# A change to a kernel

A Trainium2 kernel in Tile. Each change is traced through the code before it is run; then its result is given, and at the end why.

## The inputs

From the reference program:

~~~python
kernel_name = 'mk_cond_resid_d2_seqx_r2_135c8f'
~~~

The reference program's inputs, by name, type and shape:

~~~text
x: float32 [64, 128, 2048]
itok_B_0_15: int32 [64]
itok_B_78_3631: int32 [64]
L0_cond_weights: float32 [16, 128, 128]
L1_cond_log_dt: float32 [128]
L1_cond_C: float32 [128, 64, 2]
L1_cond_log_A_real: float32 [128, 64]
L1_cond_A_imag: float32 [128, 64]
L1_cond_D: float32 [128]
~~~

## The kernel

This version passes the check below. Lines that stand in the diff are not repeated here, as marked.

~~~python
import math
from contextlib import ExitStack
import numpy as np
import concourse.bass as bass
import concourse.tile as tile
from concourse import mybir
from concourse._compat import with_exitstack
from concourse.masks import make_identity
F32 = mybir.dt.float32
I32 = mybir.dt.int32
AF = mybir.ActivationFunctionType
ALU = mybir.AluOpType
PSUM = bass.MemoryType.PSUM
DRAM = bass.MemoryType.DRAM
P = 128
MAGIC = 12582912.0
MAGIC12 = 3072.0
TWO_PI = 6.283185
INV_2PI = 1.0 / (2.0 * math.pi)
INV_2PI_HI = round(INV_2PI * 2**14) / 2**14
INV_2PI_LO = INV_2PI - INV_2PI_HI
# ... lines 22 to 206 stand in the diff
    tc: tile.TileContext,
    x: bass.AP,
    cond: bass.AP,
    length: bass.AP,
    weights: bass.AP,
    log_dt: bass.AP,
    c_in: bass.AP,
    log_a_real: bass.AP,
    a_imag: bass.AP,
    d_in: bass.AP,
# ... lines 217 to 237 stand in the diff
    s0 = ctx.enter_context(tc.tile_pool(name="s0", bufs=6))
    dram = ctx.enter_context(tc.tile_pool(name="dram", bufs=1, space=DRAM))
    psp = ctx.enter_context(tc.tile_pool(name="psp", bufs=1, space=PSUM))
    scr = [dram.tile([P, C, HL], F32, tag=f"scr{s}", name=f"scr{s}") for s in range(NS)]
    kpad = dram.tile([C, KP], F32, tag="kpad", name="kpad")
    carry = dram.tile([NP, P, 2, B], F32, tag="carry", name="carry")
    w1d = dram.tile([S * C, C], F32, tag="w1d", name="w1d")
    rowid = const.tile([P, B], I32, tag="rowid", name="rowid")
    ident = const.tile([P, P], F32, tag="ident", name="ident")
    ptab = const.tile([P, NPAR, NP], F32, tag="ptab", name="ptab")
# ... lines 248 to 258 stand in the diff
        nc.sync.dma_start(xbs[s, n], src.rearrange("b c t -> c b t"))
    def weigh(s, b):
        w1s[s, b] = s0.tile([P, C], F32, tag="w1", name=f"w1_{s}_{b}")
# ... lines 262 to 410 stand in the diff
    NI = NS * NG
    def seg(i):
        return divmod(i, NG)
    def load(i):
        s, g = seg(i)
        xs[i] = big.tile([P, CG, HL], F32, tag="x", name=f"x_{i}")
        nc.sync.dma_start(xs[i], scr[s][:, g * CG : (g + 1) * CG, :])
    def weights_of(i):
        s, g = seg(i)
        tts[i] = s1.tile([P, CG, Q], F32, tag="tt", name=f"tt_{i}")
        row = kpad[g * CG : (g + 1) * CG, :]
        nc.gpsimd.dma_start(tts[i], bass.AP(row.tensor, row.offset, [[1, P], [KP, CG], [1, Q]]))
        pb = psp.tile([P, GP, 2, P], F32, tag="tr", name=f"pb_{i}", bufs=2)
        for d in range(GP):
            pair = g * GP + d
            for part in range(2):
# ... lines 427 to 439 stand in the diff
        first = ss[i][:, :, :, 0, 0, :]
        if s == 0:
            nc.gpsimd.memset(first, 0.0)
        else:
# ... lines 444 to 450 stand in the diff
            for c in range(2):
# ... lines 452 to 458 stand in the diff
        def times(row, new, src, own, d):
            pair = g * GP + d
            factor = ptab[:, row, pair : pair + 1]
            nc.vector.scalar_tensor_tensor(new[:, d, 0:2], src, factor, own[:, d, 0:2], ALU.mult, ALU.add)
        for m in range(max(lo, 1 if s == 0 else 0), min(hi, NQ if s < NS - 1 else NQ - 1)):
            f, k = divmod(m, KK)
            old, own = st[:, :, :, k, f, :], st[:, :, :, k + 1, f, :]
            new = st[:, :, :, 0, 1, :] if m == KK - 1 else own
            for d in range(GP):
                times(LR, new, old[:, d, 0:2], own, d)
                if d == 0:
                    nc.vector.tensor_scalar(old[:, :, 2], old[:, :, 0], -1.0, None, ALU.mult)
            for d in range(GP):
                times(LI, new, old[:, d, 1:3], new, d)
    def carry_on(i):
        s, g = seg(i)
# ... lines 475 to 488 stand in the diff
        pair = g * GP + d
        st = ss[i]
        e = es[pair // TP]
        for k in range(KK):
            for part in range(2):
                for c in range(2):
                    nc.tensor.matmul(
                        ys[i, d][:, c, k, :],
                        st[half[c], d, part, k, :, :].rearrange("p f b -> p (f b)"),
                        e[half[c], pair % TP, part, 0:Q],
                        start=False,
                        stop=(part == 1),
                        skip_group_check=True,
# ... lines 502 to 508 stand in the diff
    def store(i):
        s, g = seg(i)
        for f in range(2):
            t0 = s * SL + f * HL
            nc.sync.dma_start(out[:, g * CG : (g + 1) * CG, t0 : t0 + HL], xs[i][half[f]])
        del xs[i]
# ... lines 515 to 524 stand in the diff
            project(s, b, q, psp.tile([P, BK], F32, tag="tr", name=f"p0_{s}_{b}_{q}", bufs=2))
            done += 1
    def prepare(n):
        nonlocal begun, told
        while begun < min(n + BT * QB, len(pieces)):
            fetch(pieces[begun][0], pieces[begun][1] // BT)
            begun += BT * QB
        while told < min(n, len(pieces)):
            weigh(*pieces[told][:2])
# ... lines 534 to 555 stand in the diff
            scan(i + 1, 0, 2 if seg(i + 1)[0] == 0 else 1)
        for d in range(GP):
            if i >= 0:
                outputs(i, d)
            if nxt and d == 0:
                scan(i + 1, 2, 3) if seg(i + 1)[0] == 0 else scan(i + 1, 1, 2)
        if nxt:
# ... lines 563 to 575 stand in the diff
    "itok_B_78_3631",
    "L0_cond_weights",
    "L1_cond_log_dt",
    "L1_cond_C",
    "L1_cond_log_A_real",
    "L1_cond_A_imag",
    "L1_cond_D",
]
def kernel(**inputs):
    import concourse.bacc as bacc
    from concourse.bass_utils import run_bass_kernel_spmd
    nc = bacc.Bacc("TRN2", target_bir_lowering=False, num_devices=1)
    arrays, args = {}, []
    for name in _INS:
        a = np.ascontiguousarray(inputs[name])
        arrays[f"in_{name}_dram"] = a
        args.append(nc.dram_tensor(f"in_{name}_dram", a.shape, mybir.dt.from_np(a.dtype), kind="ExternalInput").ap())
    shape = arrays["in_x_dram"].shape
    args.append(nc.dram_tensor("out_0_dram", shape, F32, kind="ExternalOutput").ap())
    with tile.TileContext(nc) as tc:
        cond_resid_ssm_kernel(tc, *args)
    r = run_bass_kernel_spmd(nc, [arrays], core_ids=[0])
    return r.results[0]["out_0_dram"]
~~~

## The check

Each version is built for the chip and then run in the instruction-level simulator with its race detector on. The run must end, and the outputs must be finite and agree with the reference within bounds. A version can fail by a data race, a semaphore race, a deadlock, NaN or inf, wrong values, a read of memory that it has not written, or a refusal by the build. The simulator fills memory that was never written with NaN and refuses most reads of bytes that still belong to an earlier tile. Tile gives a tile its slot at its first write; tiles of one tag take their slots in the order in which the code first writes them, while other ready work may be reordered; a deadlock over slots is found when the kernel is built.

## Change 1, to the kernel above

~~~diff
--- before.py
+++ after.py
@@ -22,185 +22,268 @@
 LN2_HI = round(math.log(2.0) * 2**14) / 2**14
 LN2_LO = math.log(2.0) - LN2_HI
 LOG2E = 1.0 / math.log(2.0)
-DRE, FHI, FLO, CR, CI, LR, LI = range(7)
-NPAR = 7
+DRE, FHI, FLO, PHI, AMP, NAMP, LR, LI = range(8)
+NPAR = 8
 Q = 128
-NS = 2
-GP = 2
+SEGS = (1024, 1024)
 TP = 4
-def _frac(nc, t, k):
-    nc.vector.tensor_scalar(k, t, MAGIC, MAGIC, ALU.add, ALU.subtract)
-    nc.vector.tensor_tensor(t, t, k, ALU.subtract)
-def _exp(nc, pool, out, x, n, name):
-    k = pool.tile([P, n], F32, tag=f"{name}_k", name=f"{name}_k")
-    ki = pool.tile([P, n], I32, tag=f"{name}_ki", name=f"{name}_ki")
-    nc.vector.tensor_scalar(x, x, -87.0, 88.0, ALU.max, ALU.min)
-    nc.vector.tensor_scalar(k, x, LOG2E, MAGIC, ALU.mult, ALU.add)
-    nc.vector.tensor_scalar(k, k, MAGIC, None, ALU.subtract)
-    nc.vector.scalar_tensor_tensor(x, k, -LN2_HI, x, ALU.mult, ALU.add)
-    nc.vector.scalar_tensor_tensor(x, k, -LN2_LO, x, ALU.mult, ALU.add)
-    nc.vector.tensor_scalar(out, x, 1.0 / math.factorial(8), 1.0 / math.factorial(7), ALU.mult, ALU.add)
-    for d in range(6, -1, -1):
-        nc.vector.tensor_tensor(out, out, x, ALU.mult)
-        nc.vector.tensor_scalar(out, out, 1.0 / math.factorial(d), None, ALU.add)
-    nc.vector.tensor_scalar(ki, k, 127.0, float(2**23), ALU.add, ALU.mult)
-    nc.vector.tensor_tensor(out, out, ki.bitcast(F32), ALU.mult)
-def _parameters(nc, pool, psp, ptab, wk, ident, log_dt, c_in, log_a_real, a_imag, meanwhile):
-    N = a_imag.shape[1]
-    V = nc.vector
-    def new(name, n=N):
-        return pool.tile([P, n], F32, tag=name, name=name)
-    logs = new("logs", N + 1)
-    nc.scalar.dma_start(logs[:, 0:1], log_dt.rearrange("(h o) -> h o", o=1))
-    nc.scalar.dma_start(logs[:, 1 : N + 1], log_a_real)
-    aim = new("aim")
-    nc.scalar.dma_start(aim, a_imag)
-    cc = pool.tile([P, N, 2], F32, tag="cc", name="cc")
-    nc.scalar.dma_start(cc, c_in)
-    exps = new("exps", N + 1)
-    _exp(nc, pool, exps, logs, N + 1, "xl")
-    dt = exps[:, 0:1]
-    are = new("are")
-    V.tensor_scalar(are, exps[:, 1 : N + 1], -1.0, None, ALU.mult)
-    dre = new("dre")
-    V.tensor_scalar(dre, are, dt, None, ALU.mult)
-    dim = new("dim")
-    V.tensor_scalar(dim, aim, dt, None, ALU.mult)
-    hi, lo, fhi, flo = new("hi"), new("lo"), new("fhi"), new("flo")
-    V.tensor_scalar(lo, dim, 4097.0, None, ALU.mult)
-    V.tensor_tensor(hi, lo, dim, ALU.subtract)
-    V.tensor_tensor(hi, lo, hi, ALU.subtract)
-    V.tensor_tensor(lo, dim, hi, ALU.subtract)
-    V.tensor_scalar(fhi, dim, INV_2PI, MAGIC12, ALU.mult, ALU.add)
-    V.tensor_scalar(fhi, fhi, MAGIC12, None, ALU.subtract)
-    V.scalar_tensor_tensor(flo, hi, INV_2PI_HI, fhi, ALU.mult, ALU.subtract)
-    V.scalar_tensor_tensor(flo, lo, INV_2PI_HI, flo, ALU.mult, ALU.add)
-    V.scalar_tensor_tensor(flo, dim, INV_2PI_LO, flo, ALU.mult, ALU.add)
-    turns = pool.tile([P, 2, 2, N], F32, tag="turns", name="turns")
-    tk = pool.tile([P, 2, 2, N], F32, tag="tk", name="tk")
-    for i, steps in enumerate((1.0, float(Q))):
-        t, k = turns[:, i, 0, :], tk[:, i, 0, :]
-        V.tensor_scalar(t, fhi, steps, None, ALU.mult)
-        _frac(nc, t, k)
-        V.scalar_tensor_tensor(t, flo, steps, t, ALU.mult, ALU.add)
-        _frac(nc, t, k)
-        V.tensor_scalar(turns[:, i, 1, :], t, 0.25, None, ALU.add)
-        _frac(nc, turns[:, i, 1, :], tk[:, i, 1, :])
-    trig = pool.tile([P, 2, 2, N], F32, tag="trig", name="trig")
-    half = new("half")
-    meanwhile()
-    nc.scalar.activation(trig, turns, AF.Sin, scale=TWO_PI)
-    nc.scalar.activation(half, turns[:, 0, 0, :], AF.Sin, scale=TWO_PI / 2)
-    x, em = new("x"), new("em")
-    V.tensor_scalar(x, dre, -32.0, 1.0 / 64, ALU.max, ALU.mult)
-    V.tensor_scalar(em, x, 1.0 / math.factorial(9), 1.0 / math.factorial(8), ALU.mult, ALU.add)
+ATAN = [
+    c / (4 * math.pi)
+    for c in (
+        0.9999993329,
+        -0.3332985605,
+        0.1994653599,
+        -0.1390853351,
+        0.0964200441,
+        -0.0559098861,
+        0.0218612288,
+        -0.0040540580,
+    )
+]
+def _weave(*chains):
+    chains = list(chains)
+    while chains:
+        for chain in list(chains):
+            if chain in chains and next(chain, chain) is chain:
+                chains = [c for c in chains if c is not chain]
+            yield
+def _exp(V, out, x, k, ki):
+    V.tensor_scalar(x, x, -87.0, 88.0, ALU.max, ALU.min)
+    yield
+    V.tensor_scalar(k, x, LOG2E, MAGIC, ALU.mult, ALU.add)
+    yield
+    V.tensor_scalar(k, k, MAGIC, None, ALU.subtract)
+    yield
+    V.scalar_tensor_tensor(x, k, -LN2_HI, x, ALU.mult, ALU.add)
+    yield
+    V.scalar_tensor_tensor(x, k, -LN2_LO, x, ALU.mult, ALU.add)
+    yield
+    V.tensor_scalar(out, x, 1.0 / math.factorial(8), None, ALU.mult)
+    yield
+    V.tensor_scalar(ki, k, 127.0, float(2**23), ALU.add, ALU.mult)
     for d in range(7, 0, -1):
-        V.tensor_tensor(em, em, x, ALU.mult)
-        V.tensor_scalar(em, em, 1.0 / math.factorial(d), None, ALU.add)
-    V.tensor_tensor(em, em, x, ALU.mult)
-    for _ in range(6):
-        V.scalar_tensor_tensor(em, em, 2.0, em, ALU.add, ALU.mult)
-    zr, zi, tmp = new("zr"), new("zi"), new("tmp")
-    V.tensor_tensor(zr, em, trig[:, 0, 1, :], ALU.mult)
-    V.tensor_tensor(half, half, half, ALU.mult)
-    V.scalar_tensor_tensor(zr, half, -2.0, zr, ALU.mult, ALU.add)
-    V.scalar_tensor_tensor(zi, em, 1.0, trig[:, 0, 0, :], ALU.add, ALU.mult)
-    cr, ci = cc[:, :, 0], cc[:, :, 1]
-    nr, ni = new("nr"), new("ni")
-    V.tensor_tensor(nr, cr, zr, ALU.mult)
-    V.tensor_tensor(tmp, ci, zi, ALU.mult)
-    V.tensor_tensor(nr, nr, tmp, ALU.subtract)
-    V.tensor_tensor(ni, cr, zi, ALU.mult)
-    V.tensor_tensor(tmp, ci, zr, ALU.mult)
-    V.tensor_tensor(ni, ni, tmp, ALU.add)
-    big, ar, ai, den = new("big"), new("ar"), new("ai"), new("den")
-    V.tensor_scalar(big, aim, -1.0, None, ALU.mult)
-    V.tensor_tensor(big, big, aim, ALU.max)
-    V.scalar_tensor_tensor(big, are, -1.0, big, ALU.mult, ALU.max)
-    V.reciprocal(big, big)
-    V.tensor_tensor(ar, are, big, ALU.mult)
-    V.tensor_tensor(ai, aim, big, ALU.mult)
-    V.tensor_tensor(den, ar, ar, ALU.mult)
-    V.tensor_tensor(tmp, ai, ai, ALU.mult)
-    V.tensor_tensor(den, den, tmp, ALU.add)
-    V.reciprocal(den, den)
-    V.tensor_tensor(den, den, big, ALU.mult)
-    gr, gi = new("gr"), new("gi")
-    V.tensor_tensor(gr, nr, ar, ALU.mult)
-    V.tensor_tensor(tmp, ni, ai, ALU.mult)
-    V.tensor_tensor(gr, gr, tmp, ALU.add)
-    V.tensor_tensor(gr, gr, den, ALU.mult)
-    V.tensor_tensor(gi, ni, ar, ALU.mult)
-    V.tensor_tensor(tmp, nr, ai, ALU.mult)
-    V.tensor_tensor(gi, gi, tmp, ALU.subtract)
-    V.tensor_tensor(gi, gi, den, ALU.mult)
-    x2, s, r, i2, p, q = new("x2"), new("s"), new("r"), new("i2"), new("p"), new("q")
-    def root(y, x):
-        nc.scalar.activation(y, x, AF.Sqrt)
-        V.tensor_scalar(y, y, 1e-20, None, ALU.max)
-        V.reciprocal(tmp, y)
-        V.tensor_tensor(tmp, tmp, x, ALU.mult)
-        V.tensor_tensor(y, y, tmp, ALU.add)
-        V.tensor_scalar(y, y, 0.5, None, ALU.mult)
-    V.scalar_tensor_tensor(s, gr, -1.0, gr, ALU.mult, ALU.max)
-    V.scalar_tensor_tensor(p, gi, -1.0, gi, ALU.mult, ALU.max)
-    V.tensor_tensor(s, s, p, ALU.max)
-    V.tensor_scalar(s, s, 1e-30, None, ALU.max)
-    V.reciprocal(x2, s)
-    V.tensor_tensor(r, gr, x2, ALU.mult)
-    V.tensor_tensor(i2, gi, x2, ALU.mult)
-    V.tensor_scalar(s, s, 2.0, None, ALU.mult)
-    V.tensor_tensor(p, r, r, ALU.mult)
-    V.tensor_tensor(q, i2, i2, ALU.mult)
-    V.tensor_tensor(p, p, q, ALU.add)
-    root(q, p)
-    V.scalar_tensor_tensor(p, r, -1.0, r, ALU.mult, ALU.max)
-    V.tensor_tensor(x2, q, p, ALU.add)
-    V.tensor_scalar(x2, x2, 0.5, None, ALU.mult)
-    root(p, x2)
-    V.reciprocal(q, p)
-    V.scalar_tensor_tensor(q, q, 0.5, i2, ALU.mult, ALU.mult)
-    root(x2, s)
-    V.tensor_tensor(p, p, x2, ALU.mult)
-    V.tensor_tensor(q, q, x2, ALU.mult)
-    c1r, c1i = new("c1r"), new("c1i")
-    V.tensor_scalar(r, r, 0.0, None, ALU.is_lt)
-    V.tensor_tensor(tmp, q, p, ALU.subtract)
-    V.tensor_tensor(tmp, tmp, r, ALU.mult)
-    V.tensor_tensor(c1r, p, tmp, ALU.add)
-    V.tensor_tensor(c1i, q, tmp, ALU.subtract)
-    mag = pool.tile([P, N], F32, tag="mag2", name="mag2")
-    arg = pool.tile([P, N], F32, tag="arg2", name="arg2")
-    V.tensor_scalar(arg, dre, float(Q), None, ALU.mult)
-    _exp(nc, pool, mag, arg, N, "xm")
-    lr, li = new("lr"), new("li")
-    V.tensor_tensor(lr, mag, trig[:, 1, 1, :], ALU.mult)
-    V.tensor_tensor(li, mag, trig[:, 1, 0, :], ALU.mult)
-    rows = pool.tile([P, NPAR, 2, N], F32, tag="rows", name="rows")
-    for row, src, scale in (
-        (DRE, dre, 1.0),
-        (FHI, fhi, 1.0),
-        (FLO, flo, 1.0),
-        (CR, c1r, 1.0),
-        (CI, c1i, 1.0),
-        (LR, lr, 1.0),
-        (LI, li, 1.0),
-    ):
+        V.scalar_tensor_tensor(out, out, 1.0 / math.factorial(d), x, ALU.add, ALU.mult)
+        yield
+    V.scalar_tensor_tensor(out, out, 1.0, ki.bitcast(F32), ALU.add, ALU.mult)
+    yield
+class _Parameters:
+    def __init__(self, nc, pool, psp, ptab, wk, ident, log_dt, c_in, log_a_real, a_imag):
+        self.nc, self.V, self.psp, self.ptab, self.wk, self.ident = nc, nc.vector, psp, ptab, wk, ident
+        N = self.N = a_imag.shape[1]
+        self.pool = pool
+        self.logs = self.new("logs", N + 1)
+        nc.scalar.dma_start(self.logs[:, 0:1], log_dt.rearrange("(h o) -> h o", o=1))
+        nc.scalar.dma_start(self.logs[:, 1 : N + 1], log_a_real)
+        self.aim = self.new("aim")
+        nc.scalar.dma_start(self.aim, a_imag)
+        self.cc = pool.tile([P, N, 2], F32, tag="cc", name="cc")
+        nc.scalar.dma_start(self.cc, c_in)
+        self.exps = self.new("exps", N + 1)
+        self.dre, self.dim = self.new("dre"), self.new("dim")
+        self.fhi, self.flo = self.new("fhi"), self.new("flo")
+        self.turns = pool.tile([P, 2, 2, N], F32, tag="turns", name="turns")
+        self.trig = pool.tile([P, 2, 2, N], F32, tag="trig", name="trig")
+        self.half = self.new("half")
+        self.em, self.mag, self.den = self.new("em"), self.new("mag"), self.new("den")
+        self.ar, self.ai = self.new("ar"), self.new("ai")
+        self.gr, self.gi = self.new("gr"), self.new("gi")
+        self.phi = pool.tile([P, 2, N], F32, tag="phi", name="phi")
+        self.turn1 = pool.tile([P, 2, N], F32, tag="turn1", name="turn1")
+    def new(self, name, n=None, dtype=F32):
+        return self.pool.tile([P, n or self.N], dtype, tag=name, name=name)
+    def rates(self):
+        N, V = self.N, self.V
+        yield from _exp(V, self.exps, self.logs, self.new("xl_k", N + 1), self.new("xl_ki", N + 1, I32))
+        dt = self.exps[:, 0:1]
+        V.tensor_scalar(self.dim, self.aim, dt, None, ALU.mult)
+        yield
+        V.tensor_scalar(self.dre, self.exps[:, 1 : N + 1], dt, -1.0, ALU.mult, ALU.mult)
+        yield
+    def frequencies(self):
+        V, dim, fhi, flo, turns = self.V, self.dim, self.fhi, self.flo, self.turns
+        hi, lo = self.new("hi"), self.new("lo")
+        tk = self.pool.tile([P, 2, self.N], F32, tag="tk", name="tk")
+        V.tensor_scalar(lo, dim, 4097.0, None, ALU.mult)
+        yield
+        V.tensor_scalar(fhi, dim, INV_2PI, MAGIC12, ALU.mult, ALU.add)
+        V.tensor_tensor(hi, lo, dim, ALU.subtract)
+        yield
+        V.tensor_scalar(fhi, fhi, MAGIC12, None, ALU.subtract)
+        V.tensor_tensor(hi, lo, hi, ALU.subtract)
+        yield
+        V.tensor_scalar(turns[:, 0, 0, :], fhi, 1.0, None, ALU.mult)
+        V.tensor_scalar(turns[:, 0, 1, :], fhi, float(Q), None, ALU.mult)
+        V.tensor_tensor(lo, dim, hi, ALU.subtract)
+        yield
+        V.scalar_tensor_tensor(flo, hi, INV_2PI_HI, fhi, ALU.mult, ALU.subtract)
+        V.tensor_scalar(tk, turns[:, 0], MAGIC, MAGIC, ALU.add, ALU.subtract)
+        yield
+        V.scalar_tensor_tensor(flo, lo, INV_2PI_HI, flo, ALU.mult, ALU.add)
+        V.tensor_tensor(turns[:, 0], turns[:, 0], tk, ALU.subtract)
+        yield
+        V.scalar_tensor_tensor(flo, dim, INV_2PI_LO, flo, ALU.mult, ALU.add)
+        yield
+        for i, steps in enumerate((1.0, float(Q))):
+            V.scalar_tensor_tensor(turns[:, 0, i, :], flo, steps, turns[:, 0, i, :], ALU.mult, ALU.add)
+        yield
+        V.tensor_scalar(tk, turns[:, 0], MAGIC, MAGIC, ALU.add, ALU.subtract)
+        yield
+        V.tensor_tensor(turns[:, 0], turns[:, 0], tk, ALU.subtract)
+        yield
+        V.tensor_scalar(turns[:, 1], turns[:, 0], 0.25, None, ALU.add)
+        yield
+        V.tensor_scalar(tk, turns[:, 1], MAGIC, MAGIC, ALU.add, ALU.subtract)
+        yield
+        V.tensor_tensor(turns[:, 1], turns[:, 1], tk, ALU.subtract)
+        yield
+    def sines(self):
+        self.nc.scalar.activation(self.trig, self.turns, AF.Sin, scale=TWO_PI)
+        self.nc.scalar.activation(self.half, self.turns[:, 0, 0, :], AF.Sin, scale=TWO_PI / 2)
+    def decays(self):
+        V, x, em = self.V, self.new("x"), self.em
+        V.tensor_scalar(x, self.dre, -32.0, 1.0 / 64, ALU.max, ALU.mult)
+        yield
+        V.tensor_scalar(em, x, 1.0 / math.factorial(9), None, ALU.mult)
+        yield
+        for d in range(8, 0, -1):
+            V.scalar_tensor_tensor(em, em, 1.0 / math.factorial(d), x, ALU.add, ALU.mult)
+            yield
+        for _ in range(6):
+            V.scalar_tensor_tensor(em, em, 2.0, em, ALU.add, ALU.mult)
+            yield
+    def inverse(self):
+        V, are, aim = self.V, self.exps[:, 1 : self.N + 1], self.aim
+        big, tmp, ar, ai, den = self.new("big"), self.new("tmp0"), self.ar, self.ai, self.den
+        V.scalar_tensor_tensor(big, aim, -1.0, aim, ALU.mult, ALU.max)
+        yield
+        V.tensor_tensor(big, big, are, ALU.max)
+        yield
+        V.reciprocal(big, big)
+        yield
+        V.scalar_tensor_tensor(ar, are, -1.0, big, ALU.mult, ALU.mult)
+        V.tensor_tensor(ai, aim, big, ALU.mult)
+        yield
+        V.tensor_tensor(den, ar, ar, ALU.mult)
+        V.tensor_tensor(tmp, ai, ai, ALU.mult)
+        yield
+        V.tensor_tensor(den, den, tmp, ALU.add)
+        yield
+        V.reciprocal(den, den)
+        yield
+        V.tensor_tensor(den, den, big, ALU.mult)
+        yield
+    def decay_of_chunk(self):
+        arg = self.new("arg")
+        self.V.tensor_scalar(arg, self.dre, float(Q), None, ALU.mult)
+        yield
+        yield from _exp(self.V, self.mag, arg, self.new("xm_k"), self.new("xm_ki", None, I32))
+    def gains(self):
+        V, trig, half, em = self.V, self.trig, self.half, self.em
+        zr, zi, nr, ni = self.new("zr"), self.new("zi"), self.new("nr"), self.new("ni")
+        t1, t2, gr, gi = self.new("t1"), self.new("t2"), self.gr, self.gi
+        V.tensor_tensor(half, half, half, ALU.mult)
+        V.tensor_tensor(zr, em, trig[:, 1, 0, :], ALU.mult)
+        V.scalar_tensor_tensor(zi, em, 1.0, trig[:, 0, 0, :], ALU.add, ALU.mult)
+        V.scalar_tensor_tensor(zr, half, -2.0, zr, ALU.mult, ALU.add)
+        cr, ci = self.cc[:, :, 0], self.cc[:, :, 1]
+        V.tensor_tensor(t1, ci, zi, ALU.mult)
+        V.tensor_tensor(ni, cr, zi, ALU.mult)
+        V.tensor_tensor(nr, cr, zr, ALU.mult)
+        V.tensor_tensor(t2, ci, zr, ALU.mult)
+        V.tensor_tensor(nr, nr, t1, ALU.subtract)
+        V.tensor_tensor(ni, ni, t2, ALU.add)
+        V.tensor_tensor(gr, nr, self.ar, ALU.mult)
+        V.tensor_tensor(t2, nr, self.ai, ALU.mult)
+        V.tensor_tensor(t1, ni, self.ai, ALU.mult)
+        V.tensor_tensor(gi, ni, self.ar, ALU.mult)
+        V.tensor_tensor(gr, gr, t1, ALU.add)
+        V.tensor_tensor(gi, gi, t2, ALU.subtract)
+        V.tensor_tensor(gr, gr, self.den, ALU.mult)
+        V.tensor_tensor(gi, gi, self.den, ALU.mult)
+        yield
+    def phases(self):
+        V, gr, gi, phi = self.V, self.gr, self.gi, self.phi[:, 0, :]
+        a, b, z, zz = self.new("a"), self.new("b"), self.new("z"), self.new("zz")
+        sw, neg = self.new("sw"), self.new("neg")
+        V.scalar_tensor_tensor(a, gr, -1.0, gr, ALU.mult, ALU.max)
+        V.scalar_tensor_tensor(b, gi, -1.0, gi, ALU.mult, ALU.max)
+        yield
+        V.tensor_tensor(z, a, b, ALU.max)
+        V.tensor_tensor(sw, b, a, ALU.is_gt)
+        yield
+        V.tensor_scalar(z, z, 1e-30, None, ALU.max)
+        V.tensor_tensor(a, a, b, ALU.min)
+        yield
+        V.reciprocal(z, z)
+        yield
+        V.tensor_tensor(z, z, a, ALU.mult)
+        yield
+        V.tensor_tensor(zz, z, z, ALU.mult)
+        V.tensor_scalar(neg, gr, 0.0, None, ALU.is_lt)
+        yield
+        V.tensor_scalar(phi, zz, ATAN[7], None, ALU.mult)
+        yield
+        for d in range(6, 0, -1):
+            V.scalar_tensor_tensor(phi, phi, ATAN[d], zz, ALU.add, ALU.mult)
+            yield
+        V.scalar_tensor_tensor(phi, phi, ATAN[0], z, ALU.add, ALU.mult)
+        yield
+        for mirror, at in ((sw, 0.125), (neg, 0.25)):
+            V.tensor_scalar(a, phi, -2.0, at, ALU.mult, ALU.add)
+            yield
+            V.tensor_tensor(a, a, mirror, ALU.mult)
+            yield
+            V.tensor_tensor(phi, phi, a, ALU.add)
+            yield
+        V.tensor_scalar(a, gi, 0.0, -2.0, ALU.is_lt, ALU.mult)
+        yield
+        V.scalar_tensor_tensor(phi, a, 1.0, phi, ALU.add, ALU.mult)
+        yield
+        V.tensor_scalar(self.phi[:, 1, :], phi, 0.25, None, ALU.add)
+        yield
+    def phase_sines(self):
+        self.nc.scalar.activation(self.turn1, self.phi, AF.Sin, scale=TWO_PI)
+    def sizes(self):
+        V, gr, gi = self.V, self.gr, self.gi
+        sin, cos = self.turn1[:, 0, :], self.turn1[:, 1, :]
+        self.wr, self.wi = self.new("wr"), self.new("wi")
+        p, q, self.amp = self.new("p"), self.new("q"), self.new("amp")
+        V.tensor_tensor(p, sin, sin, ALU.mult)
+        V.tensor_tensor(q, sin, cos, ALU.mult)
+        yield
+        V.tensor_scalar(p, p, -4.0, 2.0, ALU.mult, ALU.add)
+        V.scalar_tensor_tensor(q, q, 4.0, gi, ALU.mult, ALU.mult)
+        yield
+        V.tensor_tensor(p, p, gr, ALU.mult)
+        yield
+        V.tensor_tensor(self.amp, p, q, ALU.add)
+        yield
+        V.tensor_tensor(self.wr, self.amp, cos, ALU.mult)
+        V.scalar_tensor_tensor(self.wi, self.amp, -1.0, sin, ALU.mult, ALU.mult)
+        yield
+    def steps_of_chunk(self):
+        self.lr, self.li = self.new("lr"), self.new("li")
+        self.V.tensor_tensor(self.lr, self.mag, self.trig[:, 1, 1, :], ALU.mult)
+        self.V.tensor_tensor(self.li, self.mag, self.trig[:, 0, 1, :], ALU.mult)
+        yield
+    def spread(self, name, *rows):
+        N, V = self.N, self.V
+        out = self.pool.tile([P, 4, 2, N], F32, tag=name, name=name)
+        for i, (src, scale) in enumerate(rows):
+            V.tensor_scalar(out[:, i], src.unsqueeze(1).to_broadcast([P, 2, N]), scale, None, ALU.mult)
+        return out
+    def lay(self, name, rows, n, to):
+        ps = self.psp.tile([P, 4, P], F32, tag="tr", name=name, bufs=2)
+        for k in range(n):
+            self.nc.tensor.transpose(ps[:, k, :], rows[:, k].rearrange("p a n -> p (a n)"), self.ident)
         for f in range(2):
-            V.tensor_scalar(rows[:, row, f, :], src, scale, None, ALU.mult)
-    for r0 in range(0, NPAR, 4):
-        n = min(4, NPAR - r0)
-        ps = psp.tile([P, 4, P], F32, tag="tr", name=f"ppar_{r0}", bufs=2)
-        for k in range(n):
-            nc.tensor.transpose(ps[:, k, :], rows[:, r0 + k, :, :].rearrange("p a n -> p (a n)"), ident)
-        for f in range(2):
-            lanes = slice(f * N, (f + 1) * N)
-            V.tensor_copy(ptab[lanes, r0 : r0 + n, :], ps[lanes, 0:n, f::2])
-    V.memset(wk, 0.0)
-    for f in range(2):
-        lanes = slice(f * N, (f + 1) * N)
-        V.tensor_copy(wk[lanes, 0, :, f], ptab[lanes, CR, :])
-        V.tensor_scalar(wk[lanes, 1, :, f], ptab[lanes, CI, :], -1.0, None, ALU.mult)
+            lanes = slice(f * self.N, (f + 1) * self.N)
+            got = ps[lanes, 0:n, :].rearrange("p k (j f d) -> p f k j d", f=2, d=2)[:, f]
+            self.V.tensor_copy(to(lanes, f, n), got)
+    def row(self, r0):
+        return lambda lanes, f, n: self.ptab[lanes, r0 : r0 + n, :].rearrange("p k (j d) -> p k j d", d=2)
+    def weight(self, lanes, f, n):
+        return self.wk[lanes, 0:n, :, f].rearrange("p k (j d) -> p k j d", d=2)
 @with_exitstack
 def cond_resid_ssm_kernel(
     ctx: ExitStack,
@@ -217,21 +300,25 @@
     out: bass.AP,
 ):
     nc = tc.nc
+    ctx.enter_context(tc.manual_schedule())
     B, C, L = x.shape
     S = weights.shape[0]
     N = a_imag.shape[1]
-    SL = L // NS
+    NS = len(SEGS)
+    SL = SEGS[0]
     HL = SL // 2
     KK = HL // Q
     NQ = 2 * KK
     BK = 512
     NP = C // 2
+    GP = 8 // KK
     NG = NP // GP
     CG = 2 * GP
     NT = NP // TP
     NE = Q + 1
     KP = 2 * Q
-    assert C == P == Q and B == P // 2 and N == P // 2 and KK * P == BK and TP * Q == BK
+    assert sum(SEGS) == L and set(SEGS) == {SL} and KK == 4
+    assert C == P == Q and B == P // 2 and N == P // 2 and TP * Q == BK
     const = ctx.enter_context(tc.tile_pool(name="const", bufs=1))
     tab = ctx.enter_context(tc.tile_pool(name="tab", bufs=1))
     big = ctx.enter_context(tc.tile_pool(name="big", bufs=9))
@@ -248,11 +335,15 @@
     wk = const.tile([P, 2, NP, 2], F32, tag="wk", name="wk")
     drow = const.tile([2, NP], F32, tag="drow", name="drow")
     quarter = const.tile([P, 1], F32, tag="quarter", name="quarter")
-    nc.vector.memset(quarter, math.pi / 2)
     steps = const.tile([P, NE], F32, tag="steps", name="steps")
     mask = const.tile([P, NS, HL], I32, tag="mask", name="mask")
     xbs, w1s = {}, {}
     BT = 2
+    QB = SL // BK
+    RAW = 8
+    AHEAD = 8
+    WAHEAD = 4
+    w_rows = weights.rearrange("s c d -> (s c) d")
     def fetch(s, n):
         xbs[s, n] = big.tile([P, BT, SL], F32, tag="x", name=f"xb_{s}_{n}")
         src = x[n * BT : (n + 1) * BT, :, s * SL : (s + 1) * SL]
@@ -262,149 +353,184 @@
         nc.gpsimd.indirect_dma_start(
             out=w1s[s, b],
             out_offset=None,
-            in_=w1d,
+            in_=w_rows if s == 0 and b < RAW else w1d,
             in_offset=bass.IndirectOffsetOnAxis(ap=rowid[:, b : b + 1], axis=0),
         )
+    def add_one(b):
+        nc.vector.tensor_tensor(w1s[0, b], w1s[0, b], ident, ALU.add)
     def project(s, b, q, ps):
         n, r = divmod(b, BT)
         own = xbs[s, n][:, r, :]
         cols = slice(q * BK, (q + 1) * BK)
         nc.tensor.matmul(ps, w1s[s, b], own[:, cols], start=True, stop=True)
         nc.scalar.copy(own[:, cols], ps)
-        if q == SL // BK - 1:
+        if q == QB - 1:
             to = scr[s].rearrange("(f b) c t -> b c f t", f=2)[b]
             nc.scalar.dma_start(to, own.rearrange("c (f t) -> c f t", f=2))
             del w1s[s, b]
             if r == BT - 1:
                 del xbs[s, n]
-    AHEAD = 8
-    WARM = 6
-    WAHEAD = 4
     def batch0(b):
         if b % BT == 0 and b // BT + AHEAD < B // BT:
             fetch(0, b // BT + AHEAD)
         if b + WAHEAD < B:
             weigh(0, b + WAHEAD)
         ps = psp.tile([P, 2, BK], F32, tag="y", name=f"p0_0_{b}", bufs=2)
-        for q in range(SL // BK):
+        for q in range(QB):
             project(0, b, q, ps[:, q])
+    V = nc.vector
     with tc.tile_pool(name="setup", bufs=1) as setup:
         ci = setup.tile([P, B], I32, tag="ci", name="ci")
         nc.sync.dma_start(ci, cond.rearrange("(o b) -> o b", o=1).to_broadcast([P, B]))
-        wall = setup.tile([P, S, C], F32, tag="wall", name="wall")
-        nc.sync.dma_start(wall, weights.rearrange("s c d -> c s d"))
-        for n in range(AHEAD):
-            fetch(0, n)
-        make_identity(nc, ident)
+        par = _Parameters(nc, setup, psp, ptab, wk, ident, log_dt, c_in, log_a_real, a_imag)
         chi = setup.tile([P, 1], I32, tag="chi", name="chi")
         chf = setup.tile([P, 1], F32, tag="chf", name="chf")
         nc.gpsimd.iota(chi, [[0, 1]], base=0, channel_multiplier=1)
-        nc.vector.tensor_copy(chf, chi)
+        make_identity(nc, ident)
+        wall = setup.tile([P, S, C], F32, tag="wall", name="wall")
+        for n in range(AHEAD):
+            fetch(0, n)
+            if n == 2:
+                nc.sync.dma_start(wall, weights.rearrange("s c d -> c s d"))
         cf = setup.tile([P, B], F32, tag="cf", name="cf")
         ck = setup.tile([P, B], F32, tag="ck", name="ck")
-        nc.vector.tensor_copy(cf, ci)
-        nc.vector.tensor_scalar(ck, cf, 0.0, float(S), ALU.is_lt, ALU.mult)
-        nc.vector.tensor_tensor(cf, cf, ck, ALU.add)
-        nc.vector.tensor_scalar(cf, cf, 0.0, float(S - 1), ALU.max, ALU.min)
-        nc.vector.tensor_scalar(cf, cf, float(C), chf, ALU.mult, ALU.add)
-        nc.vector.tensor_copy(rowid, cf)
-        nc.vector.tensor_tensor(wall, wall, ident.unsqueeze(1).to_broadcast([P, S, C]), ALU.add)
-        nc.gpsimd.dma_start(w1d.rearrange("(s c) d -> c s d", s=S), wall)
+        V.tensor_copy(chf, chi)
+        V.memset(quarter, math.pi / 2)
+        V.memset(wk, 0.0)
+        zero = setup.tile([P, Q], F32, tag="zero", name="zero")
+        V.memset(zero, 0.0)
+        V.tensor_copy(cf, ci)
+        V.tensor_scalar(ck, cf, 0.0, float(S), ALU.is_lt, ALU.mult)
+        V.tensor_tensor(cf, cf, ck, ALU.add)
+        V.tensor_scalar(cf, cf, 0.0, float(S - 1), ALU.max, ALU.min)
+        V.tensor_scalar(cf, cf, float(C), chf, ALU.mult, ALU.add)
+        V.tensor_copy(rowid, cf)
+        for b in range(WAHEAD):
+            weigh(0, b)
+        li = setup.tile([P, 1], I32, tag="li", name="li")
+        with nc.allow_non_contiguous_dma(reason="128 gains and 64 lengths"):
+            nc.scalar.dma_start(
+                drow.rearrange("c (j d) -> c j d", d=2), d_in.rearrange("(j c d) -> c j d", c=2, d=2)
+            )
+            for f in range(2):
+                nc.scalar.dma_start(li[f * B : (f + 1) * B, :], length.rearrange("(b o) -> b o", o=1))
+        nc.scalar.dma_start(kpad[:, Q:KP], zero)
         stepi = setup.tile([P, NE], I32, tag="stepi", name="stepi")
         ti = setup.tile([P, HL], I32, tag="ti", name="ti")
         nc.gpsimd.iota(stepi, [[-1, NE]], base=Q, channel_multiplier=0)
         nc.gpsimd.iota(ti, [[1, HL]], base=0, channel_multiplier=0)
-        for b in range(WAHEAD):
-            weigh(0, b)
-        li = setup.tile([P, 1], I32, tag="li", name="li")
-        with nc.allow_non_contiguous_dma(reason="128 gains and 64 lengths"):
-            nc.scalar.dma_start(drow, d_in.rearrange("(p c) -> c p", c=2))
-            for f in range(2):
-                nc.scalar.dma_start(li[f * B : (f + 1) * B, :], length.rearrange("(b o) -> b o", o=1))
-        zero = setup.tile([P, Q], F32, tag="zero", name="zero")
-        nc.vector.memset(zero, 0.0)
-        nc.scalar.dma_start(kpad[:, Q:KP], zero)
-        def meanwhile():
-            for b in range(WARM):
-                batch0(b)
-        _parameters(nc, setup, psp, ptab, wk, ident, log_dt, c_in, log_a_real, a_imag, meanwhile)
-        nc.vector.tensor_scalar(drow, drow, 1.0, None, ALU.add)
-        nc.vector.tensor_copy(steps, stepi)
+        def run(chain, n=None):
+            for _ in chain if n is None else zip(range(n), chain):
+                pass
         lf = setup.tile([P, 1], F32, tag="lf", name="lf")
         tf = setup.tile([P, HL], F32, tag="tf", name="tf")
-        nc.vector.tensor_copy(lf, li)
-        nc.vector.tensor_copy(tf, ti)
-        nc.vector.tensor_scalar(tf[B:P], tf[B:P], float(HL), None, ALU.add)
-        for s in range(NS):
-            if s:
-                nc.vector.tensor_scalar(tf, tf, float(SL), None, ALU.add)
-            nc.vector.tensor_scalar(mask[:, s, :], tf, lf, None, ALU.is_lt)
+        def masks():
+            V.tensor_scalar(drow, drow, 1.0, None, ALU.add)
+            V.tensor_copy(lf, li)
+            V.tensor_copy(steps, stepi)
+            yield
+            V.tensor_copy(tf, ti)
+            yield
+            V.tensor_scalar(tf[B:P], tf[B:P], float(HL), None, ALU.add)
+            yield
+            for s in range(NS):
+                if s:
+                    V.tensor_scalar(tf, tf, float(SL), None, ALU.add)
+                    yield
+                V.tensor_scalar(mask[:, s, :], tf, lf, None, ALU.is_lt)
+                yield
+        making = par.rates()
+        for b in range(3):
+            run(making, 5)
+            add_one(b)
+        run(making)
+        freq = par.frequencies()
+        others = _weave(par.decays(), par.decay_of_chunk(), par.inverse())
+        run(_weave(freq, others), 10)
+        add_one(3)
+        batch0(0)
+        batch0(1)
+        run(_weave(freq, others), 12)
+        add_one(4)
+        run(freq)
+        t1 = par.spread("rows1", (par.dre, 1.0), (par.fhi, 1.0), (par.flo, 1.0))
+        add_one(5)
+        batch0(2)
+        batch0(3)
+        par.sines()
+        run(others, 12)
+        par.lay("ppar_1", t1, 3, par.row(DRE))
+        add_one(6)
+        V.tensor_tensor(wall, wall, ident.unsqueeze(1).to_broadcast([P, S, C]), ALU.add)
+        nc.gpsimd.dma_start(w1d.rearrange("(s c) d -> c s d", s=S), wall)
+        add_one(7)
+        batch0(4)
+        run(others)
+        run(par.gains())
+        batch0(5)
+        run(_weave(par.phases(), masks(), par.steps_of_chunk()))
+        batch0(6)
+        batch0(7)
+        par.phase_sines()
+        t2 = par.spread("rows2", (par.phi[:, 0, :], 1.0))
+        batch0(8)
+        par.lay("ppar_2", t2, 1, par.row(PHI))
+        run(par.sizes())
+        t3 = par.spread("rows3", (par.amp, 1.0), (par.amp, -1.0), (par.lr, 1.0), (par.li, 1.0))
+        batch0(9)
+        par.lay("ppar_3", t3, 4, par.row(AMP))
+        t4 = par.spread("rows4", (par.wr, 1.0), (par.wi, 1.0))
+        par.lay("ppar_4", t4, 2, par.weight)
     es = [tab.tile([P, TP, 2, NE], F32, tag=f"e{g}", name=f"e_{g}") for g in range(NT)]
-    def sizes(g):
+    ts, ks = {}, {}
+    def par_of(row, g, i):
+        return ptab[:, row, g * TP + i : g * TP + i + 1]
+    def exps(g):
         for i in range(TP):
-            p = g * TP + i
-            nc.scalar.activation(es[g][:, i, 0, :], steps, AF.Exp, scale=ptab[:, DRE, p : p + 1])
-    def table(g):
-        e = es[g]
-        t = tab.tile([P, 2, TP, NE], F32, tag="t", name=f"t_{g}")
-        k = tab.tile([P, TP, NE], F32, tag="k", name=f"k_{g}")
-        def par(row, i):
-            return ptab[:, row, g * TP + i : g * TP + i + 1]
+            nc.scalar.activation(es[g][:, i, 0, :], steps, AF.Exp, scale=par_of(DRE, g, i))
+    def angles(g):
+        t = ts[g] = tab.tile([P, 2, TP, NE], F32, tag="t", name=f"t_{g}")
+        a, r = t[:, 0], t[:, 1]
         for i in range(TP):
-            nc.vector.tensor_scalar(t[:, 0, i, :], steps, par(FHI, i), None, ALU.mult)
-        yield
-        _frac(nc, t[:, 0], k)
-        yield
+            V.tensor_scalar(a[:, i, :], steps, par_of(FHI, g, i), None, ALU.mult)
+        V.tensor_scalar(r, a, MAGIC, MAGIC, ALU.add, ALU.subtract)
+        V.tensor_tensor(a, a, r, ALU.subtract)
         for i in range(TP):
-            nc.vector.scalar_tensor_tensor(t[:, 0, i, :], steps, par(FLO, i), t[:, 0, i, :], ALU.mult, ALU.add)
-        yield
-        _frac(nc, t[:, 0], k)
-        yield
-        nc.vector.scalar_tensor_tensor(t[:, 1], t[:, 0], -1.0, t[:, 0], ALU.mult, ALU.max)
-        yield
-        nc.scalar.activation(t[:, 0], t[:, 0], AF.Sin, scale=TWO_PI)
-        nc.scalar.activation(t[:, 1], t[:, 1], AF.Sin, bias=quarter, scale=-TWO_PI)
-        yield
-        for f in range(2):
-            nc.vector.tensor_tensor(t[:, f], t[:, f], e[:, :, 0, :], ALU.mult)
-            yield
-        stt = nc.vector.scalar_tensor_tensor
-        for i in range(TP):
-            sin, cos = t[:, 0, i, :], t[:, 1, i, :]
-            nc.vector.tensor_scalar(k[:, i, :], sin, par(CI, i), None, ALU.mult)
-            nc.vector.tensor_scalar(sin, sin, par(CR, i), None, ALU.mult)
-            stt(e[:, i, 0, :], cos, par(CR, i), k[:, i, :], ALU.mult, ALU.subtract)
-            stt(e[:, i, 1, :], cos, par(CI, i), sin, ALU.mult, ALU.add)
-            yield
-        pk = psp.tile([2, TP, Q], F32, tag="tr", name=f"pk_{g}", bufs=2)
+            V.tensor_scalar(r[:, i, :], steps, par_of(FLO, g, i), par_of(PHI, g, i), ALU.mult, ALU.add)
+        V.tensor_tensor(a, a, r, ALU.add)
+        V.tensor_scalar(r, a, MAGIC, MAGIC, ALU.add, ALU.subtract)
+        V.tensor_tensor(a, a, r, ALU.subtract)
+        V.scalar_tensor_tensor(r, a, -1.0, a, ALU.mult, ALU.max)
+    def sines(g):
+        nc.scalar.activation(ts[g][:, 0], ts[g][:, 0], AF.Sin, scale=TWO_PI)
+        nc.scalar.activation(ts[g][:, 1], ts[g][:, 1], AF.Sin, bias=quarter, scale=-TWO_PI)
+    def tables(g):
+        V.tensor_tensor(es[g][:, :, 1, :], ts[g][:, 0], es[g][:, :, 0, :], ALU.mult)
+        V.tensor_tensor(es[g][:, :, 0, :], ts[g][:, 1], es[g][:, :, 0, :], ALU.mult)
+        del ts[g]
+    def lags(g):
+        pk = ks[g] = psp.tile([2, TP, Q], F32, tag="tr", name=f"pk_{g}", bufs=2)
         for i in range(TP):
             for part in range(2):
-                nc.tensor.matmul(
-                    pk[:, i, :], wk[:, part, g * TP + i, :], e[:, i, part, 1:NE], start=(part == 0), stop=(part == 1)
-                )
+                w = wk[:, part, g * TP + i, :]
+                nc.tensor.matmul(pk[:, i, :], w, es[g][:, i, part, 1:NE], start=(part == 0), stop=(part == 1))
+    def keep_lags(g):
         krow = tab.tile([2, TP, Q], F32, tag="krow", name=f"krow_{g}")
-        nc.scalar.copy(krow, pk)
-        yield
+        nc.scalar.copy(krow, ks[g])
+        ks[g] = krow
+    def store_lags(g):
+        krow = ks.pop(g)
         last = krow[:, :, Q - 1]
-        nc.vector.tensor_tensor(last, last, drow[:, g * TP : (g + 1) * TP], ALU.add)
+        V.tensor_tensor(last, last, drow[:, g * TP : (g + 1) * TP], ALU.add)
         h0 = 2 * g * TP
         nc.gpsimd.dma_start(kpad[h0 : h0 + 2 * TP, 0:Q].rearrange("(p c) q -> c p q", c=2), krow)
-        yield
-    def tables():
-        for g in range(NT):
-            yield from table(g)
-    making = tables()
-    def advance(n):
-        for _ in range(n):
-            next(making, None)
-    advance(5)
-    for b in range(WARM, B):
-        batch0(b)
-        if b - WARM < NT // 2:
-            sizes(2 * (b - WARM))
-            sizes(2 * (b - WARM) + 1)
-        else:
-            advance(4)
+    plan = {}
+    for g in range(NT):
+        a = 13 + 5 * g // 2
+        for lag, step in enumerate((angles, sines, tables, lags, keep_lags, store_lags)):
+            plan.setdefault(a + lag, []).append((step, g))
+        early = 10 + g if g < 4 else 12 + 10 * (g // 4) + g % 4 // 2
+        plan.setdefault(early, []).append((exps, g))
     s1 = ctx.enter_context(tc.tile_pool(name="s1", bufs=2))
     xs, us, ss, bts, tts, ys = {}, {}, {}, {}, {}, {}
     half = [slice(0, B), slice(B, P)]
@@ -427,13 +553,16 @@
                 nc.tensor.transpose(pb[:, d, part, :], es[pair // TP][:, pair % TP, part, 1:NE], ident)
         bts[i] = s1.tile([P, GP, 2, P], F32, tag="bt", name=f"bt_{i}")
         nc.scalar.copy(bts[i], pb)
-    def turn(i, c):
-        u = s1.tile([P, KK, P], F32, tag="u", name=f"u_{i}_{c}", bufs=CG + 2)
-        tr = psp.tile([P, KK, P], F32, tag="tr", name=f"tr_{i}_{c}", bufs=2)
+    def channel(n):
+        return n % 2 * 2 + n // 2
+    def turn(i, n):
+        c = channel(n)
+        u = s1.tile([P, KK, P], F32, tag="u", name=f"u_{i}_{n}", bufs=CG + 2)
+        tr = psp.tile([P, KK, P], F32, tag="tr", name=f"tr_{i}_{n}", bufs=2)
         for k in range(KK):
             nc.tensor.transpose(tr[:, k, :], xs[i][:, c, k * Q : (k + 1) * Q], ident)
         nc.scalar.copy(u, tr)
-        us[i, c] = u
+        us[i, n] = u
     def states(i):
         s, g = seg(i)
         ss[i] = s1.tile([P, GP, 3, KK + 1, 2, B], F32, tag="s", name=f"s_{i}", bufs=2)
@@ -444,7 +573,8 @@
             for d in range(GP):
                 nc.gpsimd.dma_start(first[:, d, 0:2], carry[g * GP + d])
     def inputs(i, d):
-        last = seg(i)[0] == NS - 1
+        s, g = seg(i)
+        last = s == NS - 1
         nv = BK - B if last else BK
         for part in range(2):
             v = psp.tile([P, BK], F32, tag="v", name=f"v_{i}_{d}_{part}", bufs=2)
@@ -452,7 +582,8 @@
                 rhs = us[i, 2 * d + c].rearrange("p k r -> p (k r)")
                 nc.tensor.matmul(v[half[c], 0:nv], bts[i][:, d, part, half[c]], rhs[:, 0:nv], start=True, stop=True)
             own = ss[i][:, d, part, 1:, :, :].rearrange("p k f b -> p (k f b)")
-            nc.scalar.activation(own[:, 0:nv], v[:, 0:nv], AF.Copy, scale=(1.0 if part == 0 else -1.0))
+            row = ptab[:, (AMP, NAMP)[part], g * GP + d : g * GP + d + 1]
+            nc.scalar.activation(own[:, 0:nv], v[:, 0:nv], AF.Copy, scale=row)
     def scan(i, lo, hi):
         s, g = seg(i)
         st = ss[i]
@@ -475,14 +606,14 @@
         if s < NS - 1:
             for d in range(GP):
                 nc.gpsimd.dma_start(carry[g * GP + d], ss[i][:, d, 0:2, KK, 1, :])
-    def inside(i, c):
-        if c % 2 == 0:
-            ys[i, c // 2] = psp.tile([P, 2, KK, Q], F32, tag="y", name=f"y_{i}_{c}", bufs=2)
-        y = ys[i, c // 2][:, c % 2]
-        u = us.pop((i, c))
+    def inside(i, n):
+        if n % 2 == 0:
+            ys[i, n // 2] = psp.tile([P, 2, KK, Q], F32, tag="y", name=f"y_{i}_{n}", bufs=2)
+        y = ys[i, n // 2][:, n % 2]
+        u = us.pop((i, n))
         for k in range(KK):
             nc.tensor.matmul(
-                y[:, k, :], u[:, k, :], tts[i][:, c, :], start=(k == 0), stop=False, skip_group_check=True
+                y[:, k, :], u[:, k, :], tts[i][:, n, :], start=(k == 0), stop=False, skip_group_check=True
             )
     def outputs(i, d):
         s, g = seg(i)
@@ -502,7 +633,7 @@
                     )
         keep_k = mask[:, s, :].rearrange("r (k t) -> r k t", k=KK)
         nc.vector.copy_predicated(
-            xs[i][:, 2 * d : 2 * d + 2, :].rearrange("r c (k t) -> r c k t", k=KK),
+            xs[i][:, d::2, :].rearrange("r c (k t) -> r c k t", k=KK),
             keep_k.unsqueeze(1).to_broadcast([P, 2, KK, Q]),
             ys.pop((i, d))[:, :, :, ::-1],
         )
@@ -515,10 +646,10 @@
     SPAN = 28
     QB = SL // BK
     pieces = [(s, b, q) for s in range(1, NS) for b in range(B) for q in range(QB)]
+    FILL = 12
     begun = told = done = 0
     def due(i):
-        s, k = divmod(max(i, 0), NG)
-        return min(len(pieces), s * B * QB + min(B * QB, B * QB * k // SPAN))
+        return min(len(pieces), FILL + (len(pieces) - FILL) * (i + 1) // SPAN)
     def some(n):
         nonlocal begun, told, done
         for s, b, q in pieces[done : done + n]:
@@ -534,22 +665,21 @@
             told += QB
     def iteration(i):
         nxt = i + 1 < NI
-        if i + 2 < NI and i >= 0:
-            load(i + 2)
+        if i + 3 < NI:
+            load(i + 3)
         if nxt:
             weights_of(i + 1)
             states(i + 1)
         prepare(due(i + 1))
         quota = due(i) - done
-        for c in range(CG):
+        for n in range(CG):
             if nxt:
-                turn(i + 1, c)
+                turn(i + 1, n)
             if i >= 0:
-                inside(i, c)
-            some(quota * (c + 1) // CG - quota * c // CG)
+                inside(i, n)
+            some(quota * (n + 1) // CG - quota * n // CG)
         if i >= 0:
             carry_on(i)
-        advance(4)
         if nxt:
             for d in range(GP):
                 inputs(i + 1, d)
@@ -563,13 +693,18 @@
             scan(i + 1, 3 if seg(i + 1)[0] == 0 else 2, NQ)
         if i >= 0:
             store(i)
+    for b in range(10, B):
+        batch0(b)
+        for step, g in plan.get(b, ()):
+            step(g)
+        if b >= 60:
+            prepare(b - 59)
+    prepare(8)
     load(0)
     load(1)
-    iteration(-1)
-    with tc.manual_schedule():
-        for i in range(NI):
-            iteration(i)
-    assert next(making, None) is None
+    some(8)
+    for i in range(-1, NI):
+        iteration(i)
 _INS = [
     "x",
     "itok_B_0_15",
~~~

### Trace

1. The diff, hunk by hunk.
- Constants: rows PHI, AMP, NAMP replace CR, CI; `NPAR = 8`; `SEGS`; `ATAN`.
- `_Parameters`: generator chains; `turns`/`trig` axes swapped; `spread` ([P,4,2,N]); `lay` (PSUM tag "tr", new channel order).
- Head: `tc.manual_schedule()` over the whole kernel; `GP = 8 // KK` = 2.
- `weigh`: raw weights for b < 8, then `add_one`.
- Setup: reordered; `drow` permuted; `batch0(0..9)` interleaved.
- Tables: `ts`, `ks`, `plan`; tag "k" gone; tags "t", "krow" (bufs 1), "tr".
- `turn`, `inputs`, `inside`, `outputs`: `channel(n)`, scale from AMP/NAMP, `d::2`.
- `due`, `load(i + 3)`, `advance` removed; the tail loop calls `prepare` early.

2. Can tag "w1" (bufs 6) run out in segment 0? `batch0(b)` weighs b+4 before projecting b, so five tiles are live. `add_one(b)` precedes `batch0(b)` for every b in 0..7. `add_one(4)` follows `batch0(0)`, which weighs 4; `add_one(5)` follows `batch0(1)`; 6 and 7 follow `batch0(2)`, `batch0(3)`. The first read of `w1d` is `weigh(0, 8)` in `batch0(4)`, traced after `nc.gpsimd.dma_start(w1d..., wall)`. Closed.

3. Does "w1" hold at the tail? `pieces` has 128 entries, two per batch row. At b=60, `prepare(1)` weighs (1,0), `told` = 2; segment 0 has 61..63 live. b=61: nothing. b=62: `prepare(3)` weighs (1,1). `prepare(8)` adds (1,2), (1,3): four live. `some(8)` frees them. In `iteration(-1)`: `due(0)` = 12 + 116//28 = 16, so `prepare(16)` weighs (1,4)..(1,7); quota = 12 − 8 = 4. In `iteration(0)`: `due(1)` = 20, live 6..9. Later steps of 4 or 5 pieces: done up to `due(i-1)`, told up to `due(i+1)`, at most about 9 pieces, so 5 or 6 rows. That fits six slots.

4. Tag "x" (bufs 9). `batch0(b)` fetches n = b/2 + 8 while tile b/2 is live: nine, as `AHEAD` was before. After b=60 the live segment-0 tiles are 30, 31; `prepare(1)` fetches while begun < 5: (1,0), (1,1). `prepare(8)` needs begun ≥ 12: three tiles. `load(0)`, `load(1)` make five; `some(8)` frees two. `iteration(-1)`: load(2), fetches to begun 20: xb 2,3,4 plus xs 0,1,2 = 6. `iteration(0)`: load(3), begun 24, xb 3,4,5 plus xs 0..3 = 7. Steady state is four xs plus at most four xb. `load(32)` occurs at i=29; `due(27)` = 128, so `scr[1]` is complete in trace order by then.

5. Tag "t" (bufs 1) and the plan. a = 13, 15, 18, 20, ..., 50 for g=15. `angles(g)` at a, `tables(g)` at a+2. When a(g+1) = a(g)+2 both fall on one b; entries are appended in g order, so `tables(g)` comes first on VectorE and releases the slot. "krow": `keep_lags(g)` at a+4, `store_lags(g)` at a+5, next `keep_lags` at ≥ a+6. `pk` lives from a+3 to a+4, one at a time. The last step is b=55 < 64. `exps(g)`: 10..13 for g<4; g=4,5 at 22, g=6,7 at 23; a(4)=23, `tables(4)` at 25. g=8 at 32, a=33; g=12 at 42, a=43. Each precedes its `tables`. Each `lay` tile is drained by copies traced directly behind it.

6. SBUF: `tab` loses "k"; setup gains rows1..4 (2 KiB each, against 3.5 KiB) and more 256-byte tiles. The total is not formed here; growth is a few KiB. `es` tiles are first written after setup closes, as are `s1` tiles.

7. Is any parameter read before its write? The chains advance through `_weave`. `run(freq)` exhausts `freq`, so `spread("rows1")` sees final `flo`. A fresh `_weave(freq, others)` continues the same generators; `zip(range(n), chain)` tests `range` first and loses no step. `run(others)` ends before `gains`. `steps_of_chunk` reads `mag` and `trig`, both written. `spread` writes rows 0..n−1 and `lay` transposes only those n. All eight `ptab` rows are written: 0–2, 3, 4–7. `wk` is memset, then column f of lanes f is filled. `steps` is written in `masks`, run to the end.

8. The axes of `trig`: index [sin/cos, 1/Q]. `zr` uses [1,0] = cos of one step; `zi` [0,0]; `lr` [1,1]; `li` [0,1]; `half` turns[0,0]. All agree.

9. The channel map. `lay` splits columns as (j f d): channel 4j+2f+d goes to lanes f, pair 2j+d. `drow[c, 2j+d]` = D[4j+2c+d], the same. `turn` slot n=2d+c takes channel(n) = (n%2)·2 + n//2 = 2c+d of the group; group g = j. Agrees. `inputs` reads `us[i, 2d+c]`. `store_lags` writes kpad row h0+2p+c = 2·pair+c; `tts[:, n]` is row 4g+n = 2(2g+d)+c. Agrees with `tts[i][:, n, :]`. `ys[i,d][:, c]` goes to `xs[:, d::2][c]` = channel d+2c. Consistent.

10. The algebra. g = |g|e^{iθ}; `ATAN` divided by 4π yields θ/2 in turns. Swap mirror: phi + (0.125 − 2phi) = 0.125 − phi; negative real: 0.25 − phi; sign from `gi`. So φ = θ/2, phi in [−0.25, 0.25], phi+0.25 in [0, 0.5]; 0.5·6.283185 is below π. amp = gr(2 − 4sin²φ) + 4 sinφ cosφ·gi = 2|g|cos(θ − 2φ) ≈ 2|g|. The table is e = λ^k e^{iφ}. Old table: λ^k c1 with c1² = 2g. Lag kernel: wr·Re e − amp·sinφ·Im e = amp·Re(e^{2iφ}λ^k) = Re(2gλ^k), as before. State path: two tables give e^{2iφ}, and the scale (amp, −amp) replaces (1, −1); v partitions are the pair's lanes, matching the `ptab` column. The arctangent error near 1e-8 enters only as a small phase error.

11. `angles`: a = frac(steps·fhi) + steps·flo + phi, reduced again to [−0.5, 0.5]; cos comes from sin(π/2 − 2π|a|). `tables` writes part 1 before overwriting part 0. The Horner forms: `_exp` builds x/8!, seven `(out + 1/d!)·x`, then `(out+1)·2^k`, degree 8. `decays` likewise gives expm1, degree 9.

12. Legality of new operands. `V.tensor_scalar(r, steps, FLO, PHI)` has two fp32 pointer scalars; the Trainium skill's page "DVE: scalar operands, raw-bit mode, write accounting and state across instructions" requires only a shared dtype. The Copy activation now takes an SBUF [128,1] pointer as scale; the Trainium skill's page "ScalarE: Activation LUTs" allows scale as a per-partition pointer, while Copy's special operand handling is not spelled out. The `lay` copy reads one PSUM input with partition plus three free dims; source and destination share `lanes`. The `drow` DMA is three-dimensional, inside the non-contiguous guard. The indirect DMA reads the input view `w_rows`, shape [S·C, C], offset 0.

13. Queue cycles under manual order: every wait found points to an earlier-traced instruction, since each slot's releasing reader is traced before the next first write (steps 2–5). `QB` is set before use. The bodies left out (`weights_of`, `states`, `some`) are not judged. `load(2)` is now issued at i=−1.

14. Weighing. No fault is certain. The riskiest new items are the pointer scale on the Copy activation, the six-slot "w1" budget in step 3 (closed by `prepare(due(i + 1))` staying within six rows), and SBUF growth in setup. The permutation and the polar form close on their lines. The forecast is a pass, with a build refusal as the next likeliest outcome.

Verdict before the run: it passes the check (chance of passing: 66 in 100).

### Result

The version passed the check. It also gave the right result on a Trainium2 chip.

## Why change 1 passed

A near version deadlocked:

~~~text
DeadlockException: Deadlock detected!
Tile t_1_631 (needed by I-632, InstTensorScalarPtr from kernel.py::495) is waiting for a slot of tag 't' of pool 'tab' (bufs=1); all of that tag's slots are held by t_0_588.
Tile xb_0_17_685 (needed by I-686, InstDMACopy from kernel.py::350) is waiting for a slot of tag 'x' of pool 'big' (bufs=9); all of that tag's slots are held by xb_0_10_321, xb_0_11_428, xb_0_12_453, xb_0_13_532, xb_0_14_562, xb_0_15_607, xb_0_16_648, xb_0_8_228, xb_0_9_272.
If the tiles on a line above must be live at the same time, raise bufs= for their tag or give some of them another tag.
  line 731, in kernel: with tile.TileContext(nc) as tc:
~~~

From that version to this one:

~~~diff
--- before.py
+++ after.py
@@ -524,11 +524,10 @@
         V.tensor_tensor(last, last, drow[:, g * TP : (g + 1) * TP], ALU.add)
         h0 = 2 * g * TP
-        to = kpad[h0 : h0 + 2 * TP, 0:Q].rearrange("(j c d) q -> c j d q", c=2, d=2)
-        nc.gpsimd.dma_start(to, krow.rearrange("c (j d) q -> c j d q", d=2))
+        nc.gpsimd.dma_start(kpad[h0 : h0 + 2 * TP, 0:Q].rearrange("(p c) q -> c p q", c=2), krow)
     plan = {}
     for g in range(NT):
         a = 13 + 5 * g // 2
         for lag, step in enumerate((angles, sines, tables, lags, keep_lags, store_lags)):
-            plan.setdefault(a + lag, []).insert(0, (step, g))
+            plan.setdefault(a + lag, []).append((step, g))
         early = 10 + g if g < 4 else 12 + 10 * (g // 4) + g % 4 // 2
         plan.setdefault(early, []).append((exps, g))
@@ -615,5 +614,5 @@
         for k in range(KK):
             nc.tensor.matmul(
-                y[:, k, :], u[:, k, :], tts[i][:, channel(n), :], start=(k == 0), stop=False, skip_group_check=True
+                y[:, k, :], u[:, k, :], tts[i][:, n, :], start=(k == 0), stop=False, skip_group_check=True
             )
     def outputs(i, d):
~~~

The weakest place is tag "t" of pool `tab`, which has one slot. `angles(g)` writes `t_g` at b = a and `tables(g)` reads it last at a + 2, both on VectorE. With `a = 13 + 5 * g // 2`, an even g has a(g+1) = a(g) + 2, so `tables(g)` and `angles(g+1)` share a `plan` entry eight times, at b = 15, 20, ..., 50. `.append((step, g))` keeps g order, so the last reader is traced before the next first write. The old `table(g)` was safe because it finished one g before starting the next.

The near version used `.insert(0, (step, g))`, which puts `angles(1)` ahead of `tables(0)` at b = 15. The message names this pair: `t_1_631`, needed by I-632, waits for the slot held by `t_0_588`. The one-slot rule comes from the code and the message. That `tc.manual_schedule()` keeps trace order on VectorE, so that `tables(0)` cannot pass the blocked write, is inferred from the message.

The wait of `xb_0_17_685` is likely a consequence: `sines(1)` blocks ScalarE ahead of the copies of `batch0(17)`, so `xb_0_8_228` is not freed. The build found the cycle, so no program reached a chip. The changed `kpad` store is not named in the message.

The trace in hindsight. Step 5 decided it: appending in g order puts `tables(g)` before `angles(g+1)`, the order whose reversal deadlocked. Step 14 left this out of its ranking of risks.

Step 3 is false in "5 or 6 rows": `due(i + 1)` exceeds `due(i - 1)` by at most 9 pieces, which is at most five rows.

Step 6 formed no space total, the "1e-8" of step 10 was a guess, and step 13 is false in calling `weights_of`, `states` and `some` left out: the kernel and the diff together print their bodies. The build settles the SBUF space and accepts the pointer scale on `AF.Copy`; the chip run gave the right result with that scale and the arctangent fit on these inputs.

To carry over. When pipeline stages are placed by a table of steps under a fixed trace order, list the entries where two groups land on the same trip. For each one-slot tag, check that the old tile's last reader is traced before the new tile's first write on the same engine.
